# A change to a kernel

A Trainium2 kernel in raw Bass. Each change is traced through the code before it is run; then its result is given, and at the end why.

## The inputs

From the reference program:

~~~python
kernel_name = 'mk_seq_postln_d1_jaxref_r4_10acc4'
_drawn_inputs = setup_inputs
def setup_inputs(seed: int=0):
    np.random.seed(seed)
    _w = jnp.asarray
    def _L0_attn_setup():
        import jax, jax.numpy as jnp
        import numpy as np
        D_MODEL = 256
        D_STATE = 16
        D_CONV = 4
        EXPAND = 2
        D_INNER = EXPAND * D_MODEL
        DT_RANK = D_MODEL // 16
        BATCH = 4
        SEQ = 512
        key = jax.random.key(seed)
        ks = jax.random.split(key, 9)
        s = lambda k, shape, sc: jax.random.normal(k, shape, jnp.float32) * sc
        x = s(ks[0], (BATCH, SEQ, D_MODEL), 1.0)
        W_in = s(ks[1], (2 * D_INNER, D_MODEL), D_MODEL ** (-0.5))
        conv_w = s(ks[2], (D_INNER, D_CONV), D_CONV ** (-0.5))
        conv_b = s(ks[3], (D_INNER,), 0.02)
        W_xproj = s(ks[4], (DT_RANK + 2 * D_STATE, D_INNER), D_INNER ** (-0.5))
        W_dt = s(ks[5], (D_INNER, DT_RANK), DT_RANK ** (-0.5))
        b_dt = jax.random.uniform(ks[6], (D_INNER,), jnp.float32, -4.0, -1.0)
        A_log = jnp.log(jnp.tile(jnp.arange(1, D_STATE + 1, dtype=jnp.float32), (D_INNER, 1)))
        D_skip = jnp.ones((D_INNER,), jnp.float32)
        W_out = s(ks[7], (D_MODEL, D_INNER), D_INNER ** (-0.5))
        return dict(x=x, W_in=W_in, conv_w=conv_w, conv_b=conv_b, W_xproj=W_xproj, W_dt=W_dt, b_dt=b_dt, A_log=A_log, D_skip=D_skip, W_out=W_out)
    _L0_attn_in = _L0_attn_setup()
    def _L0_ffn_setup():
        import jax, jax.numpy as jnp
        import numpy as np
        DIM = 256
        HIDDEN = 768
        SCALE = 1.0 / 127.0
        def _dequant(w_int, dtype):
            return w_int.astype(dtype) * jnp.asarray(SCALE, dtype)
        key = jax.random.key(seed)
        k_x, k_g, k_u, k_d = jax.random.split(key, 4)
        x = jax.random.normal(k_x, (4, 512, DIM), dtype=jnp.float32)
        w_gate = jax.random.randint(k_g, (HIDDEN, DIM), -127, 128, dtype=jnp.int32)
        w_up = jax.random.randint(k_u, (HIDDEN, DIM), -127, 128, dtype=jnp.int32)
        w_down = jax.random.randint(k_d, (DIM, HIDDEN), -127, 128, dtype=jnp.int32)
        return {'x': x, 'w_gate': w_gate, 'w_up': w_up, 'w_down': w_down}
    _L0_ffn_in = _L0_ffn_setup()
    _d = {'L0_attn_x': _L0_attn_in['x'], 'L0_attn_W_in': _L0_attn_in['W_in'], 'L0_attn_conv_w': _L0_attn_in['conv_w'], 'L0_attn_conv_b': _L0_attn_in['conv_b'], 'L0_attn_W_xproj': _L0_attn_in['W_xproj'], 'L0_attn_W_dt': _L0_attn_in['W_dt'], 'L0_attn_b_dt': _L0_attn_in['b_dt'], 'L0_attn_A_log': _L0_attn_in['A_log'], 'L0_attn_D_skip': _L0_attn_in['D_skip'], 'L0_attn_W_out': _L0_attn_in['W_out'], 'L0_ffn_w_gate': _L0_ffn_in['w_gate'], 'L0_ffn_w_up': _L0_ffn_in['w_up'], 'L0_ffn_w_down': _L0_ffn_in['w_down']}
    _x0 = _d['L0_attn_x']
    _d['L0_attn_x'] = jax.random.normal(jax.random.fold_in(jax.random.key(seed), 1), (8, 1024, 256), dtype=_x0.dtype)
    del _x0
    return _d
def setup_inputs(seed=0):
    import zlib
    import numpy as np
    out = dict(_drawn_inputs(seed))
    spreads = {'L0_attn_D_skip': (1.0, 0.2)}
    factors = {'L0_attn_conv_b': 4.852}
    for name, (base, spread) in spreads.items():
        noise = np.random.default_rng([zlib.crc32(name.encode()), seed]).standard_normal(out[name].shape)
        drawn = base * np.exp(spread * noise) if base else spread * noise
        out[name] = jnp.asarray(drawn.astype(out[name].dtype))
    for name, factor in factors.items():
        out[name] = (out[name] * factor).astype(out[name].dtype)
    return out
~~~

## The kernel

This version passes the check below.

~~~python
from contextlib import ExitStack
import concourse.bass as bass
from concourse import mybir
P = 128
T = 512
TB = T // P
TS = 32
BATCH = 4
HTS = 2 * BATCH
DECAYS = 3
HS = 3
DM = 256
DI = 512
CB = DI // P
N = 16
R = 16
KW = 4
HD = 768
HB = HD // P
DH = DM // P
EPS = 1e-5
QUADS = CB * N // 4
LAPS = -(-QUADS // HS)
STEPS = CB * N
EXP_LN_SET = "natural_log_exp_and_others"
ALU = mybir.AluOpType
ACT = mybir.ActivationFunctionType
F32 = mybir.dt.float32
I32 = mybir.dt.int32
PE_SIDE = {
    (0, 2): [("xi", 0), ("xi", 1)], (0, 3): [("xi", 2)], (1, 1): [("z", 0)], (1, 3): [("xi", 3)],
    (2, 2): [("z", 1), ("turn", 3)], (2, 3): [("z", 2)], (3, 1): [("z", 3)], (3, 3): [("out", 0)],
    (4, 2): [("out", 1)], (6, 0): [("xproj", 0)], (6, 1): [("turn", 0)], (6, 3): [("x1T", 0)],
    (7, 0): [("x1T", 1)], (7, 1): [("dt", 0), ("dt", 1)], (7, 3): [("dt", 2), ("dt", 3)], (8, 1): [("gate", 0)],
    (9, 0): [("up", 0)], (9, 2): [("gate", 1)], (9, 3): [("up", 1), ("gate", 2)], (10, 1): [("up", 2)],
    (10, 3): [("turn", 1), ("gate", 3)], (11, 0): [("up", 3)], (12, 1): [("gate", 4)], (12, 2): [("gate", 5)],
    (12, 3): [("up", 4)], (13, 0): [("up", 5)], (14, 1): [("turn", 2), ("down", 0)], (15, 0): [("down", 1)],
}
ACT_SIDE = {
    (0, 0): [("log", 1)], (0, 1): [("xi", 0)], (0, 2): [("xi", 1)], (1, 2): [("xi", 2), ("xi", 3)],
    (1, 3): [("y", 3)], (2, 0): [("z", 0)], (2, 2): [("z", 1)], (3, 0): [("z", 2)], (3, 2): [("z", 3)],
    (6, 0): [("y", 0)], (6, 1): [("xproj", 0)], (6, 3): [("x1T", 0)], (7, 0): [("x1T", 1), ("bias", 0)],
    (7, 1): [("bias", 1)], (7, 2): [("bias", 2)], (7, 3): [("bias", 3)], (8, 1): [("tanh", 0)],
    (9, 1): [("tanh", 1)], (9, 3): [("tanh", 2), ("y", 1)], (10, 2): [("tanh", 3)], (12, 0): [("tanh", 4)],
    (12, 2): [("tanh", 5)], (12, 3): [("log", 0)], (13, 3): [("y", 2)],
}
SILU_QUAD = 4
SILU_ORDER = [
    ("side", 0), ("decay", 0), ("side", 1), ("decay", 1), ("hT", 0), ("decay", 2), ("decay", 3), ("u", 0),
    ("u", 1), ("hT", 1), ("side", 2), ("hT", 2), ("u", 2), ("side", 3), ("u", 3), ("sz", 0), ("side", 4),
    ("hT", 3), ("sz", 1), ("hT", 4), ("side", 5), ("sz", 2), ("sz", 3), ("decay", 4), ("hT", 5), ("side", 6),
    ("decay", 5), ("decay", 6), ("side", 7), ("hT", 6), ("hT", 7), ("decay", 7),
]
DVE_SIDE = {
    (0, 3): [("max", 1)], (1, 0): [("conv", 0, 0)], (1, 3): [("conv", 0, 1), ("conv", 1, 0)],
    (2, 1): [("conv", 1, 1)], (2, 2): [("conv", 2, 0), ("skip", 3)], (3, 1): [("conv", 2, 1)],
    (3, 2): [("conv", 3, 0), ("conv", 3, 1)], (5, 0): [("r1", 0)], (5, 1): [("r1", 1)], (6, 3): [("skip", 0)],
    (9, 1): [("gs", 0)], (9, 2): [("hid", 0)], (9, 3): [("gs", 1)],
    (10, 1): [("gs", 2), ("hid", 1), ("hid", 2)], (10, 3): [("skip", 1)], (11, 0): [("gs", 3)],
    (11, 2): [("hid", 3)], (12, 3): [("gs", 4)], (13, 1): [("gs", 5)], (13, 3): [("hid", 4), ("hid", 5)],
    (14, 1): [("skip", 2)], (14, 2): [("max", 0)], (15, 3): [("r2", 0), ("r2", 1)],
}
POOL_SIDE = {
    (0, 0): [("clamp", 1)], (0, 1): [("diag", 1)], (1, 0): [("std", 1)], (1, 1): [("norm", 1), ("diag", 2)],
    (2, 1): [("dtu", 1)], (3, 1): [("gate", 3)], (4, 1): [("diag", 3), ("heads", 0)], (5, 1): [("std", 0)],
    (6, 1): [("norm", 0)], (8, 1): [("clamp", 0), ("gate", 0)], (11, 1): [("gate", 1)],
    (15, 1): [("gate", 2), ("diag", 0), ("dtu", 0)],
}
RING = 2
DENSE = [
    ("xi", 0), ("xi", 1), ("xi", 2), ("z", 0), ("xi", 3), ("z", 1), ("turn", 3), ("z", 2), ("z", 3), ("out", 0),
    ("out", 1), ("xproj", 0), ("turn", 0), ("x1T", 0), ("x1T", 1), ("dt", 0), ("dt", 1), ("dt", 2), ("dt", 3),
    ("gate", 0), ("up", 0), ("gate", 1), ("up", 1), ("gate", 2), ("up", 2), ("turn", 1), ("gate", 3), ("up", 3),
    ("gate", 4), ("gate", 5), ("up", 4), ("up", 5), ("turn", 2), ("down", 0), ("down", 1), ("pass", 0),
]
HEAD = ("xi", "xproj", "dt")
TAIL = ("out", "x1T", "gate", "up", "down")
class Chunk:
    def __init__(self, row, half):
        self.row, self.half = row, half
    def __add__(self, d):
        return Chunk(self.row, self.half + d)
    @property
    def parity(self):
        return self.half % 2
    def count(self, per, i):
        return self.row * (2 * per) + (self.half * per + i)
    def tokens(self):
        return self.row * (2 * T) + self.half * T
def wait(eng, sem, value):
    if not isinstance(value, int) or value > 0:
        eng.wait_ge(sem, value)
def decay_slot(parity, i):
    return (i + parity * (STEPS % DECAYS)) % DECAYS
def decay_before(parity, i):
    if i >= DECAYS:
        return i - DECAYS
    slot = decay_slot(parity, i)
    return max(j for j in range(STEPS) if decay_slot(1 - parity, j) == slot) - STEPS
def h_slot(parity, q):
    return (q + parity) % HS
def h_offset(parity, q):
    return 0 if parity else LAPS - q // HS
def h_before(parity, q):
    if q >= HS:
        return q - HS
    slot = h_slot(parity, q)
    return max(j for j in range(QUADS) if h_slot(1 - parity, j) == slot) - QUADS
def ring_slot(what, i):
    return DENSE.index((what, i)) % RING
def in_chunk(item, kind):
    what, i = item
    if what == "pass":
        return False
    if what in TAIL or item == ("turn", CB - 1):
        return kind != "first"
    return kind != "end" and (what not in HEAD or kind != "last")
def one_round_back(what, i, kind, kind_of_previous):
    at, chunks = DENSE.index((what, i)) - RING, 0
    while True:
        if at < 0:
            at, chunks, kind = at + len(DENSE), chunks - 1, kind_of_previous
        if chunks < -1 or kind is None:
            return None
        if in_chunk(DENSE[at], kind):
            return DENSE[at], chunks
        at -= RING
def mamba_ffn(nc, x, xT, W_inT, conv_w, conv_b, W_xT, W_dtT, b_dt, A_log, D_skip, W_outT,
              w_gT, w_uT, w_dT, out):
    ROWS = x.shape[0] // (2 * T)
    bc_dram = nc.dram_tensor("bc_scratch", [2 * N, T], F32, kind="Internal").ap()
    with ExitStack() as ctx:
        def sb(name, shape, dt=F32):
            return ctx.enter_context(nc.sbuf_tensor(name, shape, dt))
        def pb(name):
            return ctx.enter_context(nc.psum_tensor(name, [P, 512], F32))
        def sem(name):
            return ctx.enter_context(nc.semaphore(name))
        w_in = sb("w_in", [P, DH, 2 * DI])
        w_x = sb("w_x", [P, CB, R + 2 * N])
        w_dt = sb("w_dt", [R, DI])
        w_out = sb("w_out", [P, CB, DM])
        w_g = sb("w_g", [P, DH, HD])
        w_u = sb("w_u", [P, DH, HD])
        w_d = sb("w_d", [P, HB, DM])
        cw = sb("cw", [P, CB, KW])
        cbias = sb("cbias", [P, CB])
        bdt = sb("bdt", [P, CB])
        dsk = sb("dsk", [P, CB])
        a_neg = sb("a_neg", [P, CB, N])
        ident = sb("ident", [P, P])
        of_token = sb("of_token", [P, TS])
        half_neg = sb("half_neg", [P, TB])
        eps = sb("eps", [P, TB])
        spare = sb("spare", [P, 1])
        xt = sb("xt", [P, 2, DH, T])
        res = sb("res", [P, TB, DM])
        xi = sb("xi", [P, CB, KW - 1 + T])
        acc = sb("acc", [P, CB, T])
        u = sb("u", [P, 2, CB, T])
        dt = sb("dt", [P, CB, T])
        dtu = sb("dtu", [P, CB, T])
        sz = sb("sz", [P, CB, T])
        b_all = sb("b_all", [P, N, T])
        c_col = sb("c_col", [P, 4, N])
        diag_c = sb("diag_c", [P, 4, N, TS])
        dbl = sb("dbl", [R + 2 * N, T])
        drive = sb("drive", [P, 4, 2, T])
        h = sb("h", [P, HS, T + LAPS, 4])
        hT = sb("hT", [P, HTS, T])
        yt = sb("yt", [P, T])
        yg = sb("yg", [P, CB, T])
        hid = sb("hid", [P, HB - CB, T])
        stats = sb("stats", [P, 2, TB, 6])
        mv = sb("mv", [P, 2, TB, 2])
        var = sb("var", [P, 2, TB])
        rstd = sb("rstd", [P, 2, TB])
        tp = [pb(f"tp{i}") for i in range(2)]
        yb = pb("yb")
        ring = [pb(f"ring{i}") for i in range(RING)]
        decay = [pb(f"decay{i}") for i in range(DECAYS)]
        def hidden_block(m):
            return xi[:, m, KW - 1:] if m < CB else hid[:, m - CB, :]
        def bank(what, i):
            return ring[ring_slot(what, i)]
        l_in = sem("l_in"); l_cv = sem("l_cv"); l_w = sem("l_w"); l_xt = [sem("l_xt0"), sem("l_xt1")]; l_res = sem("l_res")
        st_bc = sem("st_bc"); l_c = sem("l_c"); l_b = [sem(f"l_b{g}") for g in range(4)]
        st_out = sem("st_out")
        p_t = sem("p_t"); p_y = sem("p_y"); p_xi = sem("p_xi"); p_z = sem("p_z"); p_x = sem("p_x")
        p_dt = sem("p_dt"); p_turn = sem("p_turn"); p_out = sem("p_out"); p_x1T = sem("p_x1T")
        p_gate = sem("p_gate"); p_up = sem("p_up"); p_down = sem("p_down")
        a_da = sem("a_da"); a_ev = sem("a_ev"); a_xi = sem("a_xi"); a_u = sem("a_u"); a_z = sem("a_z")
        a_sz = sem("a_sz"); a_xb = sem("a_xb"); a_dbl = sem("a_dbl"); a_e = sem("a_e"); a_ln = sem("a_ln")
        a_y = sem("a_y"); a_x1T = sem("a_x1T"); a_th = sem("a_th"); a_set = sem("a_set")
        v_h = sem("v_h"); v_y = sem("v_y"); v_conv = sem("v_conv"); v_dt = sem("v_dt")
        v_r1 = sem("v_r1"); v_s1 = sem("v_s1"); v_gs = sem("v_gs")
        v_hid = sem("v_hid"); v_r2 = sem("v_r2"); v_s2 = sem("v_s2"); v_set = sem("v_set")
        g_set = sem("g_set"); g_dr = sem("g_dr"); g_dc = sem("g_dc"); g_y = sem("g_y")
        g_head = sem("g_head"); g_mn = sem("g_mn"); g_dtu = sem("g_dtu")
        g_n = [sem("g_n1"), sem("g_n2")]; g_x1 = sem("g_x1"); g_o = sem("g_o")
        conv_loads = [
            (cw[:, :, :], conv_w.rearrange("(a p) n -> p a n", p=P)),
            (cbias[:, :], conv_b),
        ]
        loads = [
            (w_x[:, :, :], W_xT.rearrange("(a p) n -> p a n", p=P)),
            (w_dt[:, :], W_dtT),
            (bdt[:, :], b_dt),
            (a_neg[:, :, :], A_log.rearrange("(a p) n -> p a n", p=P)),
            (dsk[:, :], D_skip),
            (w_out[:, :, :], W_outT.rearrange("(a p) n -> p a n", p=P)),
            (w_g[:, :, :].bitcast(I32), w_gT.rearrange("(a p) n -> p a n", p=P)),
            (w_u[:, :, :].bitcast(I32), w_uT.rearrange("(a p) n -> p a n", p=P)),
            (w_d[:, :, :].bitcast(I32), w_dT.rearrange("(a p) n -> p a n", p=P)),
        ]
        ALL_LOADED = 16 * (1 + len(loads))
        SETUP_V = 4
        block = ctx.enter_context(nc.Block())
        @block.sync
        def _(eng):
            def load_xt(k):
                eng.dma_start(xt[:, k.parity, :, :],
                              xT[:, bass.ds(k.tokens(), T)].rearrange("(a p) t -> p a t", p=P))\
                   .then_inc(l_xt[k.parity], 16)
            def spread_bc(k, b_first=False):
                wait(eng, a_dbl, k.count(2, 2))
                eng.dma_start(bc_dram, dbl[R:R + 2 * N, :]).then_inc(st_bc, 16)
                wait(eng, st_bc, k.count(16, 16))
                if b_first:
                    for g in range(4):
                        load_b(g)
                for n in range(N):
                    g, s = n // 4, n % 4
                    eng.dma_start(c_col[s:P - 3 + s:4, g, :], bc_dram[N + n, :].rearrange("(b t) -> t b", t=TS),
                                  allow_slow_non_contiguous=True).then_inc(l_c, 16)
            def load_b(g):
                src = bc_dram[4 * g:4 * g + 4, :].rearrange("(o n) t -> o n t", o=1)
                eng.dma_start(b_all[:, 4 * g:4 * g + 4, :], src.to_broadcast([P, 4, T]))\
                   .then_inc(l_b[g], 16)
            def store(k):
                wait(eng, g_o, k.count(4, 4))
                eng.dma_start(out[bass.ds(k.tokens(), T), :].rearrange("(a p) d -> p a d", p=P),
                              res[:, :, :]).then_inc(st_out, 16)
            def load_res(k):
                wait(eng, st_out, k.count(16, 0))
                eng.dma_start(res[:, :, :],
                              x[bass.ds(k.tokens(), T), :].rearrange("(a p) d -> p a d", p=P))\
                   .then_inc(l_res, 16)
            def chunk(k, tail, head, more, late=True):
                if late:
                    store(k + -2)
                if tail:
                    load_res(k + -1)
                if head:
                    spread_bc(k + 1)
                if more:
                    if tail:
                        wait(eng, p_up, k.count(6, 0))
                    else:
                        wait(eng, p_z, k.count(4, 4))
                    load_xt(k + 2)
                if head:
                    for g in range(4):
                        wait(eng, g_dr, k.count(32, 24 + 2 * g + 2))
                        load_b(g)
            load_xt(Chunk(0, 0))
            for half in (slice(0, DI), slice(DI, 2 * DI)):
                eng.dma_start(w_in[:, :, half], W_inT[:, half].rearrange("(a p) n -> p a n", p=P))\
                   .then_inc(l_in if half.start == 0 else l_w, 16)
                if half.start == 0:
                    for dst, src in conv_loads:
                        eng.dma_start(dst, src).then_inc(l_cv, 16)
            for dst, src in loads:
                eng.dma_start(dst, src).then_inc(l_w, 16)
            load_xt(Chunk(0, 1))
            spread_bc(Chunk(0, 0), b_first=True)
            for half in range(2):
                chunk(Chunk(0, half), half == 1, True, True, False)
            with eng.Fori(1, ROWS - 1) as row:
                for half in range(2):
                    chunk(Chunk(row, half), True, True, True)
            for half in range(2):
                chunk(Chunk(ROWS - 1, half), True, half == 0, False)
            kl = Chunk(ROWS - 1, 1)
            store(kl + -1)
            load_res(kl)
            store(kl)
            eng.wait_ge(st_out, 2 * ROWS * 16)
        @block.gpsimd
        def _(eng):
            tt = nc.gpsimd.tensor_tensor
            def drive_unit(k, j):
                cb, n = j // 8, 2 * (j % 8)
                wait(eng, v_h, k.count(STEPS, 2 * (j - 4) + 2))
                if cb == 0 and n % 4 == 0:
                    wait(eng, l_b[n // 4], k.count(16, 16))
                if j % 16 == 0:
                    wait(eng, g_dtu, k.count(2, j // 16 + 1))
                src = dtu[:, cb, :].rearrange("p (o t) -> p o t", o=1).to_broadcast([P, 2, T])
                tt(drive[:, j % 4, :, :], src, b_all[:, n:n + 2, :], ALU.mult).then_inc(g_dr, 1)
            def diagonals(k, g):
                if g == 0:
                    wait(eng, l_c, k.count(16 * N, 16 * N))
                wait(eng, p_y, k.count(64, -64 + 4 * (12 + g) + 4))
                mask = of_token[:, :].rearrange("p (o t) -> p o t", o=1).to_broadcast([P, N, TS])
                col = c_col[:, g, :].rearrange("p (b o) -> p b o", o=1).to_broadcast([P, N, TS])
                tt(diag_c[:, g, :, :], mask, col, ALU.mult).then_inc(g_dc, 1)
            def gate_y(k, cb):
                wait(eng, v_y, k.count(4, cb + 1))
                wait(eng, a_sz, k.count(4, cb + 1))
                tt(yg[:, cb, :], yg[:, cb, :], sz[:, cb, :], ALU.mult).then_inc(g_y, 1)
            def heads(k):
                if k.parity:
                    nc.gpsimd.tensor_copy(xi[:, :, 0:KW - 1], xi[:, :, T:T + KW - 1]).then_inc(g_head, 1)
                else:
                    nc.gpsimd.memset(xi[:, :, 0:KW - 1], 0.0).then_inc(g_head, 1)
            def clamp(k, half):
                two = slice(2 * half, 2 * half + 2)
                nc.gpsimd.tensor_scalar(dt[:, two, :], acc[:, two, :], 40.0, None, ALU.min).then_inc(g_mn, 1)
            def dt_times_u(k, half):
                two = slice(2 * half, 2 * half + 2)
                wait(eng, v_dt, k.count(2, half + 1))
                wait(eng, g_dr, k.count(32, -32 + 16 * (half + 1)))
                tt(dtu[:, two, :], dt[:, two, :], u[:, k.parity, two, :], ALU.mult).then_inc(g_dtu, 1)
            def inverse_std(k, norm):
                wait(eng, (v_s1, v_s2)[norm], k.count(8, 8))
                tt(var[:, norm, :], mv[:, norm, :, 1], eps[:, :], ALU.add).then_inc(g_n[norm], 1)
                eng.wait_ge(g_n[norm], k.count(2, 1))
                tt(rstd[:, norm, :], var[:, norm, :], half_neg[:, :], ALU.pow).then_inc(g_n[norm], 1)
            def normalise(k, norm, done):
                for tb in range(TB):
                    nc.gpsimd.tensor_scalar(res[:, tb, :], res[:, tb, :], mv[:, norm, tb, 0:1],
                                            rstd[:, norm, tb:tb + 1], ALU.subtract, ALU.mult).then_inc(done, 1)
            def before(k, q, j, tail, head, late):
                for what, i in POOL_SIDE.get((q, j), []):
                    if what == "norm" and (late if i else tail):
                        wait(eng, g_n[i], (k + (-2 if i else -1)).count(2, 2))
                    if what == "clamp" and (head or i == 1):
                        of = k if i else k + 1
                        wait(eng, a_xb, of.count(4, 2 * i + 2))
                        wait(eng, a_da, of.count(STEPS, -STEPS + 32 * (i + 1)))
                    if what == "heads" and head:
                        wait(eng, v_conv, (k + 2).count(12, 0))
            def side(k, q, j, tail, head, late, first):
                for what, i in POOL_SIDE.get((q, j), []):
                    if what == "gate":
                        if i < CB - 1:
                            gate_y(k, i)
                        elif not first:
                            gate_y(k + -1, i)
                    if what == "std" and (late if i else tail):
                        inverse_std(k + (-2 if i else -1), i)
                    if what == "norm" and (late if i else tail):
                        normalise(k + (-2 if i else -1), i, (g_x1, g_o)[i])
                    if what == "diag":
                        if i == 1 and first:
                            diagonals(k, 0)
                        if i > 0:
                            diagonals(k, i)
                        elif head:
                            diagonals(k + 1, 0)
                    if what == "heads" and head:
                        heads(k + 2)
                    if what == "clamp":
                        if i == 0 and head:
                            clamp(k + 1, 0)
                        if i == 1:
                            clamp(k, 1)
                    if what == "dtu":
                        if i == 0 and head:
                            dt_times_u(k + 1, 0)
                        if i == 1:
                            dt_times_u(k, 1)
            def chunk(k, tail, head, late=True, first=False):
                for q in range(QUADS):
                    for j in range(2):
                        before(k, q, j, tail, head, late)
                        drive_unit(k, 2 * q + j)
                        side(k, q, j, tail, head, late, first)
            nc.gpsimd.memset(ident[:, :], 0.0).then_inc(g_set, 1)
            nc.gpsimd.memset(half_neg[:, :], -0.5).then_inc(g_set, 1)
            nc.gpsimd.memset(eps[:, :], EPS).then_inc(g_set, 1)
            nc.gpsimd.memset(of_token[:, :], 1.0).then_inc(g_set, 1)
            eng.wait_ge(g_set, 4)
            nc.gpsimd.affine_select(out=ident[:, :], in_=ident[:, :], compare_op=ALU.not_equal, fill=1.0,
                                    base=0, pattern=[[-1, P]], channel_multiplier=1).then_inc(g_set, 1)
            eng.wait_ge(g_set, 5)
            for base, sign in ((0, 1), (3, -1)):
                nc.gpsimd.affine_select(out=of_token[:, :], in_=of_token[:, :], compare_op=ALU.is_ge,
                                        fill=0.0, base=base, pattern=[[-4 * sign, TS]],
                                        channel_multiplier=sign).then_inc(g_set, 1)
                eng.wait_ge(g_set, 6 if sign > 0 else 7)
            k0 = Chunk(0, 0)
            heads(k0)
            eng.wait_ge(v_conv, 12)
            heads(k0 + 1)
            eng.wait_ge(a_xb, 2)
            clamp(k0, 0)
            dt_times_u(k0, 0)
            for half in range(2):
                chunk(Chunk(0, half), half == 1, True, False, half == 0)
            with eng.Fori(1, ROWS - 1) as row:
                for half in range(2):
                    chunk(Chunk(row, half), True, True)
            for half in range(2):
                chunk(Chunk(ROWS - 1, half), True, half == 0)
            kl = Chunk(ROWS - 1, 1)
            for k, norm, done in ((kl + -1, 1, g_o), (kl, 0, g_x1), (kl, 1, g_o)):
                inverse_std(k, norm)
                eng.wait_ge(g_n[norm], k.count(2, 2))
                normalise(k, norm, done)
                if k.half == 0:
                    gate_y(kl, CB - 1)
        @block.scalar
        def _(eng):
            act = nc.scalar.activation
            def decay_step(k, i):
                cb, n = i // N, i % N
                wait(eng, v_h, k.count(STEPS, decay_before(k.parity, i) + 1))
                if i % 32 == 0:
                    wait(eng, v_dt, k.count(2, i // 32 + 1))
                act(decay[decay_slot(k.parity, i)][:, :], dt[:, cb, :], ACT.Exp,
                    scale=a_neg[:, cb, n:n + 1]).then_inc(a_da, 1)
            def evacuate(k, g):
                wait(eng, p_t, k.count(64, g + 1))
                wait(eng, p_y, k.count(64, g - HTS + 1))
                act(hT[:, g % HTS, :], tp[g % 2][:, :], ACT.Copy).then_inc(a_ev, 1)
            def copy_xi(k, cb):
                wait(eng, p_xi, k.count(4, cb + 1))
                wait(eng, g_head, k.count(1, 1))
                wait(eng, v_dt, k.count(2, -1 + cb // 2))
                if cb == 0:
                    wait(eng, p_down, k.count(2, -4))
                act(acc[:, cb, :], bank("xi", cb)[:, :], ACT.Identity, scale=cw[:, cb, KW - 1:KW],
                    bias=cbias[:, cb:cb + 1]).then_inc(a_xi, 1)
                act(xi[:, cb, KW - 1:], bank("xi", cb)[:, :], ACT.Copy).then_inc(a_xi, 1)
            def copy_z(k, cb):
                wait(eng, p_z, k.count(4, cb + 1))
                wait(eng, g_y, k.count(4, cb - 3))
                act(sz[:, cb, :], bank("z", cb)[:, :], ACT.Copy).then_inc(a_z, 1)
            def copy_y(k, cb):
                wait(eng, p_y, k.count(64, 16 * (cb + 1)))
                wait(eng, p_turn, k.count(4, cb))
                act(yt[:, :], yb[:, :], ACT.Copy).then_inc(a_y, 1)
            def silu_u(k, cb):
                wait(eng, v_conv, k.count(12, 3 * (cb + 1)))
                wait(eng, v_y, k.count(4, -4))
                act(u[:, k.parity, cb, :], acc[:, cb, :], ACT.Silu).then_inc(a_u, 1)
            def silu_z(k, cb):
                eng.wait_ge(a_z, k.count(4, cb + 1))
                act(sz[:, cb, :], sz[:, cb, :], ACT.Silu).then_inc(a_sz, 1)
            def copy_dbl(k):
                wait(eng, p_x, k.count(1, 1))
                wait(eng, st_bc, k.count(16, 0))
                for b in range(2):
                    act(dbl[:, b * T // 2:(b + 1) * T // 2], bank("xproj", 0)[b * P // 2:b * P // 2 + R + 2 * N, 0:T // 2],
                        ACT.Copy).then_inc(a_dbl, 1)
            def add_bias(k, cb):
                wait(eng, p_dt, k.count(4, cb + 1))
                act(acc[:, cb, :], bank("dt", cb)[:, :], ACT.Identity, bias=bdt[:, cb:cb + 1]).then_inc(a_xb, 1)
            def softplus_log(k, half):
                two = dt[:, 2 * half:2 * half + 2, :]
                wait(eng, g_mn, k.count(2, half + 1))
                act(two, two, ACT.Exp).then_inc(a_e, 1)
                eng.wait_ge(a_e, k.count(2, half + 1))
                act(two, two, ACT.Ln, bias=1.0).then_inc(a_ln, 1)
            def copy_x1T(k, dh):
                wait(eng, p_x1T, k.count(2, dh + 1))
                act(xt[:, (k.parity + 1) % 2, dh, :], bank("x1T", dh)[:, :], ACT.Copy).then_inc(a_x1T, 1)
            def tanh_gate(k, m, more):
                wait(eng, p_gate, k.count(6, m + 1))
                if m == 0 and more:
                    wait(eng, g_head, (k + 3).count(1, 1))
                act(hidden_block(m), bank("gate", m)[:, :], ACT.Tanh, scale=0.5).then_inc(a_th, 1)
            def side(k, q, j, tail, head, first):
                for what, i in ACT_SIDE.get((q, j), []):
                    if what == "xi" and head:
                        copy_xi(k + 1, i)
                    if what == "z":
                        copy_z(k, i)
                    if what == "xproj" and head:
                        copy_dbl(k + 1)
                    if what == "bias" and head:
                        add_bias(k + 1, i)
                    if what == "log" and i == 0 and head:
                        nc.scalar.preload_act_table_set(EXP_LN_SET)
                        softplus_log(k + 1, 0)
                    if what == "log" and i == 1:
                        softplus_log(k, 1)
                    if what == "y":
                        if i < CB - 1:
                            copy_y(k, i)
                        elif not first:
                            copy_y(k + -1, i)
                    if what == "x1T" and tail:
                        copy_x1T(k + -1, i)
                    if what == "tanh" and tail:
                        tanh_gate(k + -1, i, head)
            def decays(k, q, j, head):
                i = 4 * q + 2 + j
                if i < STEPS:
                    decay_step(k, i)
                elif head:
                    decay_step(k + 1, i - STEPS)
            def evacuations(k, q, j, first):
                if q >= 1:
                    evacuate(k, 4 * (q - 1) + j)
                elif not first:
                    evacuate(k + -1, 60 + j)
            def silu_quads(k, q, tail, head):
                for step in SILU_ORDER:
                    what, i = step
                    if what == "decay":
                        decays(k, q + i // 4, i % 4, head)
                    if what == "hT":
                        evacuations(k, q + i // 4, i % 4, False)
                    if what == "side":
                        side(k, q + i // 4, i % 4, tail, head, False)
                    if what == "u" and head:
                        silu_u(k + 1, i)
                    if what == "sz":
                        silu_z(k, i)
            def chunk(k, tail, head, first=False):
                q = 0
                while q < QUADS:
                    if q == SILU_QUAD:
                        silu_quads(k, q, tail, head)
                        q += 2
                        continue
                    for j in range(4):
                        decays(k, q, j, head)
                        evacuations(k, q, j, first)
                        side(k, q, j, tail, head, first)
                    q += 1
            k0 = Chunk(0, 0)
            eng.wait_ge(l_cv, 16 * len(conv_loads))
            for cb in range(CB):
                copy_xi(k0, cb)
            for cb in range(CB):
                silu_u(k0, cb)
            copy_dbl(k0)
            nc.scalar.preload_act_table_set(EXP_LN_SET)
            eng.wait_ge(l_w, ALL_LOADED)
            act(a_neg[:, :, :], a_neg[:, :, :], ACT.Exp).then_inc(a_set, 1)
            for cb in range(CB):
                add_bias(k0, cb)
            softplus_log(k0, 0)
            eng.wait_ge(v_set, SETUP_V)
            decay_step(k0, 0)
            decay_step(k0, 1)
            for half in range(2):
                chunk(Chunk(0, half), half == 1, True, half == 0)
            with eng.Fori(1, ROWS - 1) as row:
                for half in range(2):
                    chunk(Chunk(row, half), True, True)
            for half in range(2):
                chunk(Chunk(ROWS - 1, half), True, half == 0)
            kl = Chunk(ROWS - 1, 1)
            for g in range(60, 64):
                evacuate(kl, g)
            copy_y(kl, CB - 1)
            for dh in range(DH):
                copy_x1T(kl, dh)
            for m in range(HB):
                tanh_gate(kl, m, False)
        @block.vector
        def _(eng):
            tt, ts, stt = nc.vector.tensor_tensor, nc.vector.tensor_scalar, nc.vector.scalar_tensor_tensor
            def scan(k, i):
                q = i // 4
                wait(eng, a_da, k.count(STEPS, i + 1))
                if i % 2 == 0:
                    wait(eng, g_dr, k.count(32, i // 2 + 1))
                if i % 4 == 0:
                    wait(eng, p_t, k.count(64, 4 * h_before(k.parity, q) + 4))
                start = 0.0
                if k.parity:
                    start = h[:, h_slot(0, q), h_offset(0, q) + T - 1, i % 4:i % 4 + 1]
                    if i % 4 == 0 and q < 2:
                        eng.wait_ge(v_h, (k + -1).count(STEPS, STEPS - 4 + 4 * q))
                at = h_offset(k.parity, q)
                nc.vector.tensor_tensor_scan(h[:, h_slot(k.parity, q), at:at + T, i % 4],
                                             decay[decay_slot(k.parity, i)][:, :],
                                             drive[:, (i // 2) % 4, i % 2, :], start, ALU.mult, ALU.add)\
                  .then_inc(v_h, 1)
            def add_skip(k, cb):
                wait(eng, p_turn, k.count(4, cb + 1))
                if cb == 0:
                    wait(eng, p_out, k.count(2, 0))
                    wait(eng, a_u, k.count(4, 4))
                stt(yg[:, cb, :], u[:, k.parity, cb, :], dsk[:, cb:cb + 1], bank("turn", cb)[:, :], ALU.mult, ALU.add)\
                    .then_inc(v_y, 1)
            def conv(k, cb, part):
                if part == 0:
                    wait(eng, a_xi, k.count(8, 2 * cb + 2))
                for tap in ((2,), (1, 0))[part]:
                    if tap < 2:
                        eng.wait_ge(v_conv, k.count(12, 3 * cb + 2 - tap))
                    stt(acc[:, cb, :], xi[:, cb, tap:tap + T], cw[:, cb, tap:tap + 1], acc[:, cb, :],
                        ALU.mult, ALU.add).then_inc(v_conv, 1)
            def softplus_max(k, half):
                two = slice(2 * half, 2 * half + 2)
                wait(eng, a_ln, k.count(2, half + 1))
                tt(dt[:, two, :], acc[:, two, :], dt[:, two, :], ALU.max).then_inc(v_dt, 1)
            def add_and_stats(k, i, norm, ready, what, done, stat):
                wait(eng, ready, k.count(2, i + 1))
                if norm == 0 and i == 0:
                    wait(eng, l_res, k.count(16, 16))
                two = res[:, 2 * i:2 * i + 2, :]
                tt(two, bank(what, i)[:, :].rearrange("p (a d) -> p a d", a=2), two, ALU.add).then_inc(done, 1)
                eng.wait_ge(done, k.count(2, i + 1))
                for tb in (2 * i, 2 * i + 1):
                    nc.vector.bn_stats(stats[:, norm, tb, :], res[:, tb, :]).then_inc(stat, 1)
                eng.wait_ge(stat, k.count(8, 4 * i + 2))
                nc.vector.memset(spare[:, :], 0.0)
                for tb in (2 * i, 2 * i + 1):
                    nc.vector.bn_aggr(mv[:, norm, tb, :], stats[:, norm, tb, :]).then_inc(stat, 1)
            def gate_silu(k, m):
                wait(eng, a_th, k.count(6, m + 1))
                stt(hidden_block(m), hidden_block(m), 1.0, bank("gate", m)[:, :], ALU.add, ALU.mult).then_inc(v_gs, 1)
            def hidden(k, m):
                wait(eng, p_up, k.count(6, m + 1))
                eng.wait_ge(v_gs, k.count(6, m + 1))
                tt(hidden_block(m), bank("up", m)[:, :], hidden_block(m), ALU.mult).then_inc(v_hid, 1)
            def side(k, q, j, tail, head, first):
                for what, i, *part in DVE_SIDE.get((q, j), []):
                    if what == "max":
                        if i == 1:
                            softplus_max(k, 1)
                        elif head:
                            softplus_max(k + 1, 0)
                    if what == "conv" and head:
                        conv(k + 1, i, part[0])
                    if what == "skip":
                        if i < CB - 1:
                            add_skip(k, i)
                        elif not first:
                            add_skip(k + -1, i)
                    if what == "r1" and tail:
                        add_and_stats(k + -1, i, 0, p_out, "out", v_r1, v_s1)
                    if what == "gs" and tail:
                        gate_silu(k + -1, i)
                    if what == "hid" and tail:
                        hidden(k + -1, i)
                    if what == "r2" and tail:
                        add_and_stats(k + -1, i, 1, p_down, "down", v_r2, v_s2)
            def chunk(k, tail, head, first=False):
                for q in range(QUADS):
                    for j in range(4):
                        scan(k, 4 * q + j)
                        side(k, q, j, tail, head, first)
            k0 = Chunk(0, 0)
            eng.wait_ge(l_cv, 16 * len(conv_loads))
            for cb in range(CB):
                conv(k0, cb, 0)
                conv(k0, cb, 1)
            eng.wait_ge(l_w, ALL_LOADED)
            for w, s in ((w_g, 1.0 / 127.0), (w_u, 1.0 / 127.0)):
                ts(w[:, :, :], w[:, :, :].bitcast(I32), s, None, ALU.mult).then_inc(v_set, 1)
            ts(w_d[:, :, :], w_d[:, :, :].bitcast(I32), 1.0 / 127.0, 0.5, ALU.mult, ALU.mult)\
                .then_inc(v_set, 1)
            eng.wait_ge(a_set, 1)
            ts(a_neg[:, :, :], a_neg[:, :, :], -1.0, None, ALU.mult).then_inc(v_set, 1)
            softplus_max(k0, 0)
            for half in range(2):
                chunk(Chunk(0, half), half == 1, True, half == 0)
            with eng.Fori(1, ROWS - 1) as row:
                for half in range(2):
                    chunk(Chunk(row, half), True, True)
            for half in range(2):
                chunk(Chunk(ROWS - 1, half), True, half == 0)
            kl = Chunk(ROWS - 1, 1)
            add_skip(kl, CB - 1)
            for i in range(2):
                add_and_stats(kl, i, 0, p_out, "out", v_r1, v_s1)
            for m in range(HB):
                gate_silu(kl, m)
                hidden(kl, m)
            for i in range(2):
                add_and_stats(kl, i, 1, p_down, "down", v_r2, v_s2)
        @block.tensor
        def _(eng):
            mm = nc.tensor.matmul
            def transposes(k, g):
                q, f = g // 4, g % 4
                if f == 0:
                    wait(eng, v_h, k.count(STEPS, 4 * q + 4))
                wait(eng, a_ev, k.count(64, g - 1))
                for b in range(4):
                    t0 = h_offset(k.parity, q) + (4 * f + b) * TS
                    last = nc.tensor.transpose(tp[g % 2][:, b * P:(b + 1) * P],
                                               h[:, h_slot(k.parity, q), t0:t0 + TS, :].rearrange("p t s -> p (t s)"),
                                               ident[:, :])
                last.then_inc(p_t, 1)
            def sum_states(k, g):
                q, f = g // 4, g % 4
                if g % 16 == 0:
                    wait(eng, a_y, k.count(4, g // 16))
                if g < 16 and f == 0:
                    wait(eng, g_dc, k.count(4, q + 1))
                wait(eng, a_ev, k.count(64, g + 1))
                for b in range(4):
                    last = mm(yb[b * TS:(b + 1) * TS, f * P:(f + 1) * P], diag_c[:, q % 4, 4 * f + b, :],
                              hT[:, g % HTS, b * P:(b + 1) * P], start=g % 16 == 0, stop=q % 4 == 3,
                              skip_group_check=True)
                last.then_inc(p_y, 1)
            def product(bank, pairs, done):
                for i, (lhsT, rhs) in enumerate(pairs):
                    last = mm(bank, lhsT, rhs, start=i == 0, stop=i == len(pairs) - 1)
                last.then_inc(done, 1)
            def left(k, what, n):
                evacuated = {
                    "xi": (a_xi, (k + 1).count(8, 2 * n + 2)),
                    "z": (a_z, k.count(4, n + 1)),
                    "xproj": (a_dbl, (k + 1).count(2, 2)),
                    "dt": (a_xb, (k + 1).count(4, n + 1)),
                    "turn": (v_y, (k if n < CB - 1 else k + -1).count(4, n + 1)),
                    "out": (v_r1, (k + -1).count(2, n + 1)),
                    "x1T": (a_x1T, (k + -1).count(2, n + 1)),
                    "gate": (v_gs, (k + -1).count(6, n + 1)),
                    "up": (v_hid, (k + -1).count(6, n + 1)),
                    "down": (v_r2, (k + -1).count(2, n + 1)),
                }
                wait(eng, *evacuated[what])
            def room(k, what, i, kind, kind_of_previous):
                found = one_round_back(what, i, kind, kind_of_previous)
                if found is not None:
                    left(k + found[1], *found[0])
            def in_xi(k, cb):
                if cb == 0:
                    wait(eng, l_xt[k.parity], k.row * 16 + (k.half // 2 + 1) * 16)
                product(bank("xi", cb)[:, :], [(w_in[:, d, cb * P:(cb + 1) * P], xt[:, k.parity, d, :])
                                               for d in range(DH)], p_xi)
            def in_z(k, cb):
                product(bank("z", cb)[:, :], [(w_in[:, d, DI + cb * P:DI + (cb + 1) * P], xt[:, k.parity, d, :])
                                              for d in range(DH)], p_z)
            def x_proj(k):
                wait(eng, a_u, k.count(4, 4))
                wait(eng, g_dc, k.count(4, 0))
                for c in range(CB):
                    for b in range(2):
                        last = mm(bank("xproj", 0)[b * P // 2:b * P // 2 + R + 2 * N, 0:T // 2], w_x[:, c, :],
                                  u[:, k.parity, c, b * T // 2:(b + 1) * T // 2],
                                  start=c == 0, stop=c == CB - 1)
                last.then_inc(p_x, 1)
            def dt_proj(k, cb):
                if cb == 0:
                    wait(eng, a_dbl, k.count(2, 2))
                product(bank("dt", cb)[:, :], [(w_dt[:, cb * P:(cb + 1) * P], dbl[0:R, :])], p_dt)
            def turn_y(k, cb):
                wait(eng, a_y, k.count(4, cb + 1))
                for tb in range(TB):
                    last = nc.tensor.transpose(bank("turn", cb)[:, tb * P:(tb + 1) * P],
                                               yt[:, tb * P:(tb + 1) * P], ident[:, :])
                last.then_inc(p_turn, 1)
            def out_proj(k, i):
                if i == 0:
                    wait(eng, g_y, k.count(4, 4))
                for half in range(2):
                    tb = 2 * i + half
                    for c in range(CB):
                        last = mm(bank("out", i)[:, half * DM:(half + 1) * DM], yg[:, c, tb * P:(tb + 1) * P],
                                  w_out[:, c, :], start=c == 0, stop=c == CB - 1)
                last.then_inc(p_out, 1)
            def turn_x1(k, dh):
                wait(eng, g_x1, k.count(4, 4))
                for tb in range(TB):
                    last = nc.tensor.transpose(bank("x1T", dh)[:, tb * P:(tb + 1) * P],
                                               res[:, tb, dh * P:(dh + 1) * P], ident[:, :])
                last.then_inc(p_x1T, 1)
            def gate_up(k, m, weight, to, done):
                if m == 0:
                    wait(eng, a_x1T, k.count(2, 2))
                x1 = xt[:, (k.parity + 1) % 2, :, :]
                product(to[:, :], [(weight[:, d, m * P:(m + 1) * P], x1[:, d, :])
                                   for d in range(DH)], done)
            def down(k, i):
                if i == 0:
                    wait(eng, v_hid, k.count(6, 6))
                for half in range(2):
                    tb = 2 * i + half
                    for m in range(HB):
                        last = mm(bank("down", i)[:, half * DM:(half + 1) * DM],
                                  hidden_block(m)[:, tb * P:(tb + 1) * P],
                                  w_d[:, m, :], start=m == 0, stop=m == HB - 1)
                last.then_inc(p_down, 1)
            def dense(k, what, i):
                if what == "xi":
                    in_xi(k + 1, i)
                if what == "z":
                    in_z(k, i)
                if what == "xproj":
                    x_proj(k + 1)
                if what == "dt":
                    dt_proj(k + 1, i)
                if what == "turn":
                    turn_y(k if i < CB - 1 else k + -1, i)
                if what == "out":
                    out_proj(k + -1, i)
                if what == "x1T":
                    turn_x1(k + -1, i)
                if what == "gate":
                    gate_up(k + -1, i, w_g, bank("gate", i), p_gate)
                if what == "up":
                    gate_up(k + -1, i, w_u, bank("up", i), p_up)
                if what == "down":
                    down(k + -1, i)
            def side(k, q, j, kind, kind_of_previous):
                for what, i in PE_SIDE.get((q, j), []):
                    if in_chunk((what, i), kind):
                        room(k, what, i, kind, kind_of_previous)
                        dense(k, what, i)
            def chunk(k, kind, kind_of_previous):
                first = kind == "first"
                for q in range(QUADS):
                    for j in range(4):
                        g = 4 * (q - 1) + j
                        if g >= 0:
                            transposes(k, g)
                        elif not first:
                            transposes(k + -1, 64 + g)
                        side(k, q, j, kind, kind_of_previous)
                        if j % BATCH < BATCH - 1:
                            continue
                        for summed in range(g - HTS + 1, g - BATCH + 1):
                            if summed >= 0:
                                sum_states(k, summed)
                            elif not first:
                                sum_states(k + -1, 64 + summed)
            eng.wait_ge(l_in, 16)
            before = Chunk(0, 0) + -1
            in_ring = {}
            for what, i in [item for item in DENSE if item[0] in HEAD]:
                if what == "xproj":
                    eng.wait_ge(l_w, ALL_LOADED)
                slot = ring_slot(what, i)
                if slot in in_ring:
                    left(before, *in_ring[slot])
                dense(before, what, i)
                in_ring[slot] = (what, i)
            for what, i in in_ring.values():
                left(before, what, i)
            eng.wait_ge(g_set, 5)
            eng.wait_ge(v_set, SETUP_V)
            chunk(Chunk(0, 0), "first", None)
            chunk(Chunk(0, 1), "steady", "first")
            with eng.Fori(1, ROWS - 1) as row:
                for half in range(2):
                    chunk(Chunk(row, half), "steady", "steady")
            chunk(Chunk(ROWS - 1, 0), "steady", "steady")
            kl = Chunk(ROWS - 1, 1)
            chunk(kl, "last", "steady")
            for g in range(60, 64):
                transposes(kl, g)
            for g in range(60 - BATCH, 64):
                sum_states(kl, g)
            for what, i in DENSE:
                if in_chunk((what, i), "end"):
                    room(kl + 1, what, i, "end", "last")
                    dense(kl + 1, what, i)
def kernel(L0_attn_x, L0_attn_W_in, L0_attn_conv_w, L0_attn_conv_b, L0_attn_W_xproj, L0_attn_W_dt,
           L0_attn_b_dt, L0_attn_A_log, L0_attn_D_skip, L0_attn_W_out, L0_ffn_w_gate, L0_ffn_w_up,
           L0_ffn_w_down):
    import numpy as np
    import concourse.bacc as bacc
    from concourse.bass_utils import run_bass_kernel_spmd
    def columns(v):
        return np.asarray(v).reshape(-1, P).T
    x = np.ascontiguousarray(L0_attn_x).reshape(-1, DM)
    arrays = {
        "x": x, "xT": x.T, "W_inT": L0_attn_W_in.T, "conv_w": L0_attn_conv_w, "conv_b": columns(L0_attn_conv_b),
        "W_xT": L0_attn_W_xproj.T, "W_dtT": L0_attn_W_dt.T, "b_dt": columns(L0_attn_b_dt), "A_log": L0_attn_A_log,
        "D_skip": columns(L0_attn_D_skip), "W_outT": L0_attn_W_out.T, "w_gT": L0_ffn_w_gate.T,
        "w_uT": L0_ffn_w_up.T, "w_dT": L0_ffn_w_down.T,
    }
    arrays = {f"in_{k}": np.ascontiguousarray(v) for k, v in arrays.items()}
    nc = bacc.Bacc("TRN2", target_bir_lowering=False, num_devices=1, dynamic_dma_scratch_size=1024)
    args = [nc.dram_tensor(k, v.shape, mybir.dt.from_np(v.dtype), kind="ExternalInput").ap()
            for k, v in arrays.items()]
    out = nc.dram_tensor("out", x.shape, F32, kind="ExternalOutput").ap()
    mamba_ffn(nc, *args, out)
    got = run_bass_kernel_spmd(nc, [arrays], core_ids=[0]).results[0]["out"]
    return got.reshape(L0_attn_x.shape)
~~~

## The check

Each version is built for the chip and then run in the instruction-level simulator with its race detector on. The run must end, and the outputs must be finite and agree with the reference within bounds. A version can fail by a data race, a semaphore race, a deadlock, NaN or inf, wrong values, a read of memory that it has not written, or a refusal by the build. The simulator fills memory that was never written with NaN and refuses most reads of bytes that still belong to an earlier tile.

## Change 1, to the kernel above

~~~diff
--- before.py
+++ after.py
@@ -5,7 +5,7 @@
 T = 512
 TB = T // P
 TS = 32
-BATCH = 4
+BATCH = 2
 HTS = 2 * BATCH
 DECAYS = 3
 HS = 3
~~~

### Trace

1. The diff has one hunk: `BATCH` goes from 4 to 2, so `HTS = 2 * BATCH` goes from 8 to 4. It touches the shape of `hT` (now [P, 4, T]), the slot `g % HTS` in `evacuate` and `sum_states`, the `p_y` wait in `evacuate`, the range `range(g - HTS + 1, g - BATCH + 1)` in the TensorE `chunk`, the tail `range(60 - BATCH, 64)`, and the place of the sums among the side work.

2. Coverage of the sums. `j % 2 < 1` skips j=0,2. At j=1,3 the range is g-3, g-2. At q=0: j=1 has g=-3 and sums 58, 59 of k-1; j=3 has g=-1 and sums 60, 61 of k-1. At q=1: g=1 sums 62, 63 of k-1; g=3 sums 0, 1. At q=15: g=57 sums 54, 55; g=59 sums 56, 57. The tail covers 58..63. In the first chunk the negative indices are skipped. Each group is summed once and in order, so the `p_y` counts hold.

3. The `hT` ring. `evacuate(g)` waits `p_y >= g-3`, which is the completion of sum g-4, the last reader of slot g%4. `sum_states(g)` waits `a_ev >= g+1`. Both directions are ordered. Is there a cycle? For odd g, sum g-4 is issued after transpose g-2; for even g, after transpose g-1. Either way it needs only `evacuate(g-4)` and precedes transpose g. `transposes(g)` waits `a_ev >= g-1`, which is evacuate g-2. No cycle within the chunks.

4. The tail order. TensorE issues transposes 60..63 first, then sums 58..63. `transposes(kl, 62)` waits `a_ev >= 61`, evacuate 60, which waits `p_y >= 57`, sum 56, issued at q=15. `transposes(kl, 63)` waits evacuate 61, which needs sum 57, also issued. Evacuate 62 and 63 need sums 58 and 59, whose own waits are for evacuate 58 and 59 and which otherwise stand behind those transposes. The tail runs through.

5. `g_dc`. Sum g below 16 at f=0 waits `g_dc >= q+1`. Sum 0 is now at PE slot (1,3), sum 4 at (2,3), sum 8 at (3,3), sum 12 at (4,3). `diagonals(k, g)` waits `p_y` for sum 51+4g of k-1. Diag 1 at Pool (0,1) needs sum 55, issued at PE (15,1) of k-1. Diag 2 at Pool (1,1) needs sum 59, at PE (0,1). Diag 3 at Pool (4,1) needs sum 63, at PE (1,1). Diag 0 of k+1 at Pool (15,1) needs sum 51, at PE (14,1). Can Pool reach (4,1) before PE passes (4,3)? `drive_unit(9)` waits `v_h >= 12`. Scans 8..11 wait `p_t` for quad `h_before`, in the previous chunk. DVE side work up to q=2 includes ("skip",3) at (2,2), which needs turn 3 at PE (2,2). Pool ("gate",3) at (3,1) waits `a_sz` of k-1, long done. ("dtu",1) needs `v_dt`, from ACT (0,0). All of these lie before PE (4,3). PE already needs `v_h >= 16` at (4,0), and so drive unit 7. Pool (4,0) and (4,1) need nothing later from PE.

6. `yb` against `copy_y`. Sum 16 is now at PE (5,3) and waits `a_y >= 1`, which is `copy_y(k, 0)`. That stands at ACT slot (6,0), after `decays(k,6,0)` and `evacuations(k,6,0)`, and the latter is `evacuate(k, 20)`. Does evacuate 20 depend on TensorE work behind sum 16? Its line `wait(eng, p_t, k.count(64, g + 1))` needs `p_t >= 21`, transpose 20, issued at PE (6,0). At PE (5,3), g=19 and the range is 16, 17, so sum 16 stands before transpose 20 in TensorE program order. The line `wait(eng, p_y, k.count(64, g - HTS + 1))` also asks `p_y >= 17`, which is sum 16 itself.

7. The cycle. TensorE blocks in sum 16 on `wait(eng, a_y, k.count(4, g // 16))` with value 1. ScalarE blocks in evacuate 20 with `p_t` at 20 and `p_y` at 16, ahead of the only instruction that raises `a_y` to 1. `a_y` is 0 at that point in chunk (0,0): ("y",3) at (1,3) is skipped when `first`. With `BATCH = 4`, sum 16 came at PE (6,3), after transpose 20, and evacuate 20 needed only `p_y >= 13`, so the cycle is new. `silu_quads` covers q=4,5 and holds no ("y",0).

8. Anything earlier in chunk (0,0)? Sum 0 waits `a_y >= 0`, skipped, and starts a fresh `yb`. Sums 0..15 have their `hT` and `diag_c` reads ordered by `a_ev` and `g_dc`. In `SILU_ORDER`, ("hT",i) evacuates 12..19, needing sums 8..15, each issued before the matching transpose. `hT` shrinks by 8 KiB per partition, so the space limit is not reached.

9. The cycle of steps 6 and 7 holds on every schedule and is met in the first chunk, with no race found ahead of it. The forecast is a deadlock between TensorE at `sum_states(k, 16)` and ScalarE at `evacuate(k, 20)`.

Verdict before the run: it deadlocks (chance of passing: 2 in 100).

### Result

The version deadlocked.

~~~text
DeadlockException: Deadlock detected!
simulate(): machine quiescent with 6 timeline(s) still parked — deadlock:
  Core 0: ACT waits for PE, PE waits for ACT.
  The program has branches, so an instruction said to be still to come may never run.
  Core 0: ACT is stuck at I-1482 (EventSemaphore, just before kernel.py:427): p_t (Sem113) is 20 and must be >= 21. PE I-6666 (Matmult, kernel.py:691) would add 1, but comes 13 instructions after I-6651, where PE is stuck; 363 more instructions would add to it.
  Core 0: PE is stuck at I-6651 (EventSemaphore, just before kernel.py:703): a_y (Sem135) is 0 and must be >= 1. ACT I-1485 (Activation, kernel.py:444) would add 1, but comes 2 instructions after I-1482, where ACT is stuck; 23 more instructions would add to it.
  Core 0: SP is stuck at I-91 (DMACopy, kernel.py:227): a_dbl (Sem132) is 2 and must be >= 4. ACT I-1493 (Activation, kernel.py:456) would add 1, but comes 7 instructions after I-1482, where ACT is stuck; 9 more instructions would add to it.
  Core 0: DVE is stuck at I-4320 (TensorScalarPtr, kernel.py:582): a_da (Sem125) is 27 and must be >= 28. ACT I-1487 (Activation, kernel.py:422) would add 1, but comes 3 instructions after I-1482, where ACT is stuck; 356 more instructions would add to it.
  Core 0: PL is stuck at I-401 (EventSemaphore, just before kernel.py:300): a_xb (Sem131) is 4 and must be >= 6. ACT I-1511 (Activation, kernel.py:460) would add 1, but comes 18 instructions after I-1482, where ACT is stuck; 19 more instructions would add to it.
~~~

## Trying a fix

Steps 6 and 7 found this: ACT's `p_t` 20 of 21 is `evacuate(k, 20)`, and PE's `a_y` 0 of 1 is `sum_states(k, 16)`. `copy_y(k, 0)` must precede that evacuation. Its printed place is (6, 0); (5, 3) follows evacuation 17 and precedes 18, while `copy_y` 1 and 2 already stand early enough.

~~~diff
--- before.py
+++ after.py
@@ -40,5 +40,5 @@
     (0, 0): [("log", 1)], (0, 1): [("xi", 0)], (0, 2): [("xi", 1)], (1, 2): [("xi", 2), ("xi", 3)],
     (1, 3): [("y", 3)], (2, 0): [("z", 0)], (2, 2): [("z", 1)], (3, 0): [("z", 2)], (3, 2): [("z", 3)],
-    (6, 0): [("y", 0)], (6, 1): [("xproj", 0)], (6, 3): [("x1T", 0)], (7, 0): [("x1T", 1), ("bias", 0)],
+    (5, 3): [("y", 0)], (6, 1): [("xproj", 0)], (6, 3): [("x1T", 0)], (7, 0): [("x1T", 1), ("bias", 0)],
     (7, 1): [("bias", 1)], (7, 2): [("bias", 2)], (7, 3): [("bias", 3)], (8, 1): [("tanh", 0)],
     (9, 1): [("tanh", 1)], (9, 3): [("tanh", 2), ("y", 1)], (10, 2): [("tanh", 3)], (12, 0): [("tanh", 4)],
~~~

In `SILU_ORDER` the step ("side", 7) now runs `copy_y(k, 0)`. It needs sum 15, issued at PE (5,1) and needing only evacuation 15, so `a_y` rises before sum 16 at PE (5,3) needs it. Counts and tile sizes stay. The risk is a second cycle among the tighter `hT` waits and the ring; the printed sides were followed slot by slot and none was found. Chance of passing: 90 in 100.

The patched version passed the check.

The run confirms that the patched version ends with right values and no race reported; it was not run on a chip. The patch cures the fault and keeps `BATCH = 2`. On ScalarE, evacuations 18 and 19 now stand behind the copy, but the wait for sum 15 is not new to them: transposes 18 and 19, for which they wait, already come behind sum 15 on TensorE. In the forecast, "needing only evacuation 15" is false: sum 15 also stands behind transpose 16, whose `v_h` wait asks for scan 19, and sum 12's `g_dc` wait.

## Why change 1 failed

The rule comes from the code: `sum_states` for group 16 reopens `yb` and waits on `wait(eng, a_y, k.count(4, g // 16))`, so nothing ahead of `copy_y(k, 0)` on ScalarE may depend on TensorE work at or behind that sum. Before the change, groups 16..19 were summed at (6,3), behind transpose 20, and the older `p_y` count that `evacuate(k, 20)` asked for came from sum 12 at (5,3). A chip would hang too (not run): the Trainium skill, "Debugging Trainium Hangs", names unsatisfiable semaphore waits as a cause of hangs.

The trace in hindsight. Steps 6 and 7 decided it, and they hold.

Step 3 is false twice. "it needs only `evacuate(g-4)`": sums 0, 16, 32 and 48 also carry the `a_y` wait, and sums 0, 4, 8 and 12 the `g_dc` wait. "No cycle within the chunks": for g=20, sum 16 closes one through `a_y`, which step 7 found without marking step 3 as corrected.

Step 5 misplaces `v_dt`: the VectorE raises it at DVE (0,3), in `softplus_max(k, 1)`, and ACT (0,0) only gives the `a_ln` for which that waits. Both are early, so nothing turns on it. Step 5 also leaves out a wait: ahead of diagonals 3 at Pool (4,1), `before` waits for all the convolutions of the next chunk, the last at DVE (3,2). They need xi 3 from PE (1,3), which is earlier than (4,3), so its conclusion stands.

The first run bears out step 8 in that nothing stops chunk (0,0) earlier. It did not reach the tail order of step 4 or the later chunks of step 5; the patched version ran through both and passed. No step rested on left-out lines.

To carry over. When a constant moves a batch of instructions to earlier slots of a hand-placed schedule, list every wait of the moved instructions, including those taken only at some indices such as `g % 16 == 0`. For each, check that whatever stands ahead of its producer on the other engine needs nothing at or behind the moved instruction.
